# A change to a kernel

A Trainium2 kernel in raw Bass. Each change is traced through the code before it is run; then its result is given, and at the end why.

## The inputs

From the reference program:

~~~python
kernel_name = 'mk_seq_postln_d2_jaxref_r4_341c7e'
~~~

The reference program's inputs, by name, type and shape:

~~~text
L0_attn_x: float32 [4, 512, 512]
L0_attn_qk_w: float32 [512, 512]
L0_attn_vg_w: float32 [1024, 512]
L0_attn_o_w: float32 [512, 512]
L0_attn_a_w: float32 [16, 512]
L0_attn_b_w: float32 [16, 512]
L0_attn_b_bias: float32 [16]
L0_attn_beta_bias: float32 [16]
L0_attn_A_log: float32 [16]
L0_attn_dt_bias: float32 [16]
L0_attn_q_conv_w: float32 [256, 1, 4]
L0_attn_k_conv_w: float32 [256, 1, 4]
L0_attn_v_conv_w: float32 [512, 1, 4]
L0_ffn_gate_weight: float32 [8, 512]
L0_ffn_gate_up_weights: float32 [8, 704, 512]
L0_ffn_down_weights: float32 [8, 512, 352]
L0_ffn_shared_gate_up: float32 [1408, 512]
L0_ffn_shared_down: float32 [512, 704]
L1_attn_in_proj_w: float32 [2048, 512]
L1_attn_conv_w: float32 [1024, 4]
L1_attn_conv_b: float32 [1024]
L1_attn_x_proj_w: float32 [160, 1024]
L1_attn_dt_proj_w: float32 [1024, 128]
L1_attn_dt_proj_b: float32 [1024]
L1_attn_A_log: float32 [1024, 16]
L1_attn_D: float32 [1024]
L1_attn_out_proj_w: float32 [512, 1024]
L1_ffn_W_up: float32 [2048, 512]
L1_ffn_W_gate: float32 [2048, 512]
L1_ffn_W_down: float32 [512, 2048]
~~~

## The kernel

This version passes the check below. Parts that the changes do not touch are left out, as marked.

~~~python
from contextlib import ExitStack
import numpy as np
import concourse.bass as bass
from concourse import mybir
F32 = mybir.dt.float32
F32R = mybir.dt.float32r
BF16 = mybir.dt.bfloat16
U32 = mybir.dt.uint32
ALU = mybir.AluOpType
ACT = mybir.ActivationFunctionType
AX_X = mybir.AxisListType.X
ds = bass.ds
P = 128
B, T, D = 4, 512, 512
KT = D // P
NTOK = B * T
H, DK, DV = 16, 16, 32
CH = 16
NCH = T // CH
# ... lines 20 to 24 left out
E, FE = 8, 352
# ... lines 26 to 28 left out
SC = NC0 - EC
# ... lines 30 to 35 left out
DI, NS, DTR = 1024, 16, 128
NDT = DI // P
F1 = 2048
NC1 = F1 // P
# ... lines 40 to 43 left out
class Chain:
    def __init__(self, eng, sem, base=0):
        self.eng, self.sem, self.base, self.n = eng, sem, base, 0
    def link(self, ins):
        self.n += 1
        ins.then_inc(self.sem, 1)
        self.eng.wait_ge(self.sem, self.base + self.n)
def build(nc, a, out):
    ctx = ExitStack()
    with ctx:
# ... lines 54 to 60 left out
        def rview(at, size, pat=None, **kw):
# ... lines 62 to 81 left out
        txh = rview(17664, 2048, "p (k t) -> p k t", k=KT)
# ... lines 83 to 88 stand in the diff
        ar = sb("arena", [P, 47104])
        def view(at, size, pat=None, **kw):
            v = ar[:, at:at + size]
            return v.rearrange(pat, **kw) if pat else v
# ... lines 93 to 105 left out
        EX = 36864
# ... lines 107 to 115 left out
        KQX = view(EX, 4096, "p (s l w m) -> p s l w m", s=2, l=TL, w=2)
        KX, QX = KQX[:, :, :, 0], KQX[:, :, :, 1]
# ... lines 118 to 123 stand in the diff
        tA = tmpA[:].rearrange("p a t -> p (a t)")
        S = tA[:, 0:512].rearrange("p (s l v) -> p s l v", s=2, l=TL)
# ... lines 126 to 150 left out
        epsc = sb("epsc", [P, 4])
        onesd = sb("onesd", [P, P])
# ... lines 153 to 155 left out
        tsc = sb("tsc", [P, 24])
        negA = sb("negA", [H, 1])
        bb = sb("bb", [H, 1])
        psum = ctx.enter_context(nc.psum_tensor("psum", [P, 8, 512], F32))
# ... lines 160 to 169 left out
        m_in t_out t_in v_in pt_ok kx2_ok qx_ok tx_ok ax_ok kt_mm kdx_ok ks_mm r_ok tr_mm vn_ok st_mm
        s_ok o_mm o_ok osq_ok ostd_ok og_ok ms_mm kst_ok kst_mm xl_in on2 orv y_mm x_ok zr_out rl_out mk_ok sc_out gt_in0 gt_in1 ln_mean ln_c
# ... lines 172 to 179 stand in the diff
        base = {}
        def renew(new, old, at):
            s[new], base[new] = s[old], at
        def wait(eng, name, n):
            eng.wait_ge(s[name], base[name] + n)
        for new, old, at in (
# ... lines 186 to 188 left out
                ("bg_mm", "gt_d", 2 * B), ("bu_mm", "qs_ok", NQKV * B), ("bs_ok", "kx_ok", NCH), ("ba_ok", "kx2_ok", NCH),
                ("bt_mm", "qx_ok", NCH), ("bah_ok", "tx_ok", NCH), ("bal_ok", "ax_ok", NCH), ("bd_mm", "ks_mm", NCH),
# ... lines 191 to 197 stand in the diff
        lnrs = dec[:, 2:4].rearrange("p a t -> p (a t)")
# ... lines 199 to 203 left out
        gu = [view(at, 2 * D) for at in (25856, 26880, 27904, 28928, 29952, 30976)]
        dn = [view(at, D) for at in (29952, 30464, 30976, 31488, 32000, 32512)]
# ... lines 206 to 221 left out
        NT = NTOK // P
        hot = view(46080, 256, "p (i t e) -> p i t e", i=2, t=NT)
        both = view(46336, 128, "p (t e) -> p t e", t=NT)
# ... lines 225 to 236 left out
        cw = view(10496, 2048, "p (s w) -> p s w", s=2)
# ... lines 238 to 247 left out
        tgu = [view(at, 4096, "p (c w m) -> p c w m", c=4, w=2) for at in GU_AT]
        tdn = [view(at, 4096, "p (c m) -> p c m", c=8) for at in DN_AT]
        tg = view(8192, 2048, "p (c m) -> p c m", c=4)
        ts = view(10240, 1024, "p (s t) -> p s t", s=2)
        tu = view(11264, 1024, "p (s t) -> p s t", s=2)
        ta = view(12288, 1024, "p (s t) -> p s t", s=2)
# ... lines 254 to 273 left out
        def ln_act(act, q):
            square_act(act, q)
            root_act(act, q)
        def square_act(act, q):
            act.wait_ge(s["ln_c"], q + 1)
            nc.scalar.activation(lnsq, x[:, :, (q % B) * T:(q % B + 1) * T], ACT.Square).then_inc(s["ln_sq"], 1)
        def root_act(act, q):
            act.wait_ge(s["ln_var"], q + 1)
            nc.scalar.activation(lnstd, psum[:, 7], ACT.Sqrt, bias=epsc[:, 1:2]).then_inc(s["ln_std"], 1)
        def ln_dve(dve, q):
            center_dve(dve, q)
            scale_dve(dve, q)
        def center_dve(dve, q):
            v = nc.vector
            xb = x[:, :, (q % B) * T:(q % B + 1) * T]
            dve.wait_ge(s["ln_mean"], q + 1)
            v.tensor_tensor(xb, xb, psum[:, 7].unsqueeze(1).broadcast_to([P, KT, T]), ALU.subtract).then_inc(s["ln_c"], 1)
        def scale_dve(dve, q):
            root_inverse_dve(dve, q)
            apply_scale_dve(dve, q)
        def root_inverse_dve(dve, q):
            dve.wait_ge(s["ln_std"], q + 1)
            nc.vector.reciprocal(lnrs, lnstd).then_inc(s["ln_c2"], 1)
        def apply_scale_dve(dve, q):
            xb = x[:, :, (q % B) * T:(q % B + 1) * T]
            dve.wait_ge(s["ln_c2"], q + 1)
            nc.vector.tensor_tensor(xb, xb, lnrs.unsqueeze(1).broadcast_to([P, KT, T]), ALU.mult).then_inc(s["ln_done"], 1)
        def ln_pe(pe, q):
            mean_pe(pe, q)
            var_pe(pe, q)
        def mean_pe(pe, q):
            mm = nc.tensor.matmul
            pe.wait_ge(s["x_ok"], q + 1)
            xb = x[:, :, (q % B) * T:(q % B + 1) * T]
            for k in range(KT):
                ins = mm(psum[:, 7], onesd[:], xb[:, k], start=(k == 0), stop=(k == KT - 1))
            ins.then_inc(s["ln_mean"], 1)
        def var_pe(pe, q):
            mm = nc.tensor.matmul
            pe.wait_ge(s["ln_sq"], q + 1)
            for k in range(KT):
                ins = mm(psum[:, 7], onesd[:], lnsq[:, k], start=(k == 0), stop=(k == KT - 1))
            ins.then_inc(s["ln_var"], 1)
# ... lines 317 to 332 left out
        def moe_sync(sp):
# ... lines 334 to 381 left out
            store(NBLK - 1)
# ... lines 383 to 388 stand in the diff
        RING = 6
        bc_in = [(s["bc_in0"], 0), (s["bc_in1"], 0)] + [(s[f"f_gin{u}"], 16 * B * SC // 4) for u in range(4)]
# ... lines 391 to 408 stand in the diff
            def store_bc(b):
# ... lines 410 to 422 left out
            for b in range(B):
                for i in range(UN):
                    it = i // 4 if i % 4 == 0 else UN
                    if b and it < 3:
# ... lines 427 to 448 stand in the diff
            wait(pool, "rk_ini", 1)
# ... lines 450 to 455 left out
        def moe_pool(pool):
# ... lines 457 to 459 left out
            for t in range(NT):
                wait(pool, "xt_ok", t + 1)
                for i in range(2):
                    at = bass.IndirectOffsetOnAxis(ap=slot_i[:, i * NT + t:i * NT + t + 1], axis=0)
# ... lines 464 to 466 left out
            def fetch(b):
                for t in range(4):
                    for i in range(2):
                        c = i * NT + 4 * b + t
                        at = bass.IndirectOffsetOnAxis(ap=slot_i[:, c:c + 1], axis=0)
# ... lines 472 to 502 left out
            pool.sem_inc(s["t_act"], 2)
# ... lines 504 to 509 left out
                    nc.gpsimd.tensor_tensor(ta[:, u], ts[:, u], tu[:, u], ALU.mult).then_inc(s["t_act"], 1)
# ... lines 511 to 515 left out
            def silu(n):
                act.wait_ge(s["f_g"], n + 1)
                if n >= 2:
                    act.wait_ge(s["f_act"], n - 1)
                nc.scalar.activation(hs[pair(n)], psum[:, 4], ACT.Silu).then_inc(s["f_s"], 1)
            def round_h(n):
                act.wait_ge(s["f_act"], n + 1)
                if n >= 2:
                    act.wait_ge(s["f_du"], n - 1)
                cp(hah[pair(n)], ha[pair(n)]).then_inc(s["f_hh"], 1)
            def round_x(b):
                if b == 2:
                    wait(act, "bd_mm", 2 * (NBLK - 1))
                if b == 3:
                    wait(act, "wl_ok", 4 * NBLK)
                cp(xh[b], x[:, :, b * T:(b + 1) * T]).then_inc(s["xh_ok"], 1)
# ... lines 532 to 616 left out
        def scan_act(act):
# ... lines 618 to 630 left out
            def silu(b, c):
                act.wait_ge(s["c_ok"], 2 + NDT * b + c + 1)
                if b >= 2:
                    act.wait_ge(s["z_ok"], NDT * (b - 2) + c + 1)
                nc.scalar.activation(xs[:, b % 2, c], cacc[:, c % 2], ACT.Silu).then_inc(s["c_sil"], 1)
# ... lines 636 to 687 left out
            for b in range(B):
                nx = b + 1 if b + 1 < B else None
                for i in range(UN):
# ... lines 691 to 706 left out
                    if nx:
# ... lines 708 to 722 left out
# ... lines 723 to 772 stand in the diff
# ... lines 773 to 823 left out
            nc.vector.tensor_tensor(xb, xb, psum[:, 0:4], ALU.add).then_inc(s["x_ok"], 1)
        def moe_dve(dve, ch):
# ... lines 826 to 839 left out
                v.tensor_copy(dnh[pair(n)], dn[slot(n)]).then_inc(s["f_dh"], 1)
                dve.wait_ge(s["f_dh"], n + 1)
                v.tensor_tensor(dnl[pair(n)], dn[slot(n)], dnh[pair(n)].bitcast(F32), ALU.subtract).then_inc(s["f_ds"], 1)
# ... lines 843 to 848 left out
            def rest(n):
                dve.wait_ge(s["f_hh"], n + 1)
                if n >= 2:
                    dve.wait_ge(s["f_du"], n - 1)
                v.tensor_tensor(hal[pair(n)], ha[pair(n)], hah[pair(n)].bitcast(F32), ALU.subtract).then_inc(s["f_hl"], 1)
            def rest_x(b):
                dve.wait_ge(s["xh_ok"], b + 1)
                v.tensor_tensor(xl[b], x[:, :, b * T:(b + 1) * T], xh[b].bitcast(F32), ALU.subtract).then_inc(s["xl_ok"], 1)
# ... lines 857 to 892 left out
                v.tensor_tensor(xt, xt, psum[:, 6].rearrange("p (k m) -> p k m", k=KT), ALU.add).then_inc(s["x_ok"] if last else s["cx_ok"], 1)
# ... lines 894 to 927 left out
            for n in range(NA, NS2):
# ... lines 929 to 940 left out
                b, part = norm_of(n)
# ... lines 942 to 948 left out
        def residual_dve(dve, q):
            xb = x[:, :, (q % B) * T:(q % B + 1) * T]
            dve.wait_ge(s["y_mm"], q + 1)
# ... lines 952 to 957 stand in the diff
            dve.sem_inc(s["c_ok"], 2)
            dve.sem_inc(s["sc"], 4)
# ... lines 960 to 996 left out
            def gate(b, c):
                xc, yc = xs[:, b % 2, c], dt[:, b % 2, c]
                dve.wait_ge(s["ys_ok"], NDT * b + c + 1)
                v.scalar_tensor_tensor(out=yc, in0=xc, scalar=mamd[:, c:c + 1], in1=yc, op0=ALU.mult,
                                       op1=ALU.add).then_inc(s["y_ok"], 1)
# ... lines 1002 to 1014 stand in the diff
                    center_dve(dve, 2 * B - 1)
# ... lines 1016 to 1022 left out
            for b in range(B):
                nx = b + 1 if b + 1 < B else None
                for i in range(UN):
                    scan(b, i)
                    if b:
# ... lines 1028 to 1032 left out
                            times_dt(b, 1)
# ... lines 1034 to 1040 stand in the diff
                        if i == 28:
                            scale_dve(dve, 2 * B + b - 2)
                    if nx:
# ... lines 1044 to 1048 left out
                            softplus(nx, 0)
# ... lines 1050 to 1118 stand in the diff
                pe.wait_ge(s["rt_d"], b)
# ... lines 1120 to 1124 left out
        G_BANK, U_BANK = (4, 0), (5, 1)
# ... lines 1126 to 1139 left out
        def moe_pe(pe):
# ... lines 1141 to 1158 left out
            def down(n):
                b, i = divmod(n, SC)
                pe.wait_ge(s["f_ds"], n + 1)
                pe.wait_ge(s["f_hl"], n + 1)
                if i == 0:
                    if b:
                        wait(pe, "sx_ok", b)
                    else:
                        pe.wait_ge(s["x_ok"], B)
                if n == NA:
                    wait(pe, "bo_ok", NH)
                for m in range(KT):
                    wh, wl = (v[pair(n)][:, m * P:(m + 1) * P] for v in (dnh, dnl))
                    mm(psum[:, m], wh, hah[pair(n)], start=(i == 0), stop=False)
                    mm(psum[:, m], wh, hal[pair(n)], start=False, stop=False)
                    ins = mm(psum[:, m], wl, hah[pair(n)], start=False, stop=(i == SC - 1))
                ins.then_inc(s["f_du"], 1)
                if i == SC - 1:
                    pe.drain().then_inc(s["sh_mm"], 1)
# ... lines 1178 to 1285 left out
            for n in range(NA, NS2):
                b, part = norm_of(n)
# ... lines 1288 to 1301 left out
            pe.sem_inc(s["y_mm"], B)
        def scan_pe(pe):
# ... lines 1304 to 1310 stand in the diff
                    ins = mm(psum[:, bank], cw[:, n % 2, at:at + P], x[:, k, b * T:(b + 1) * T], start=(k == 0), stop=(k == KT - 1))
                ins.then_inc(s[done], 1)
                if c % 2:
                    pe.wait_ge(s[done], NDT * b + c + 1)
                    pe.sem_inc(s["cw_used"], 1)
# ... lines 1316 to 1352 left out
            def sums(b, i):
# ... lines 1354 to 1359 left out
                ins.then_inc(s["red_mm"], 1)
            def z_tile(b, c):
                if c < 2:
# ... lines 1363 to 1371 stand in the diff
                    if m == 0 and b:
                        pe.wait_ge(s["ln_std"], 2 * B + b)
                    if m == 1 and b + 2 < B:
# ... lines 1375 to 1380 stand in the diff
                    ins = mm(psum[:, OUT_BANK[m]], cw[:, n % 2, k * P:(k + 1) * P], dt[:, b % 2, k],
                             start=(k == 0), stop=(k == NDT - 1))
                if h:
                    ins.then_inc(s["cw_used"], 1)
                    pe.drain().then_inc(s["out_mm" if m < 3 else "y_mm"], 1)
# ... lines 1386 to 1398 left out
            for b in range(B):
                nx = b + 1 if b + 1 < B else None
                for i in range(UN):
                    sums(b, i)
                    if b:
                        if i % 2 and i < 2 * NDT:
                            z_tile(b - 1, i // 2)
# ... lines 1406 to 1411 stand in the diff
                        if i == 22:
                            var_pe(pe, 2 * B + b - 2)
                    if nx:
# ... lines 1415 to 1418 left out
                        if i in (44, 46):
# ... lines 1420 to 1476 stand in the diff
            for c in range(3):
                sp.dma_start(wproj[:, 4 * c:4 * c + 4], a["wproj"][:, 4 * c:4 * c + 4]).then_inc(s["wload"], 16)
# ... lines 1479 to 1510 left out
            sp.wait_ge(s["o_ok"], 2 + NCH)
            attn_post_sync(sp)
# ... lines 1513 to 1519 stand in the diff
            nc.gpsimd.memset(epsc[:, 0:1], EPS_L2).then_inc(s["ini"], 1)
            nc.gpsimd.memset(epsc[:, 1:2], EPS_LN).then_inc(s["ini"], 1)
            nc.gpsimd.memset(epsc[:, 2:3], EPS_RMS).then_inc(s["ini"], 1)
            nc.gpsimd.memset(onesd[:], 1.0 / D).then_inc(s["ini"], 1)
# ... lines 1524 to 1529 left out
            def expand(dst, src, i, done):
                nc.gpsimd.tensor_tensor(dst.rearrange("p l (h j) -> p l h j", h=8),
                                        src[:, :, ds(i * CH, CH)].unsqueeze(2).broadcast_to([P, TL, 8, CH]),
                                        bmask.unsqueeze(1).unsqueeze(3).broadcast_to([P, TL, 8, CH]),
                                        ALU.mult).then_inc(done, 1)
            with pool.Fori(0, NCH // 2) as half:
                for u in range(2):
                    c = 2 * half
# ... lines 1538 to 1543 stand in the diff
                    pool.wait_ge(s["kt_mm"], c + u + 1)
# ... lines 1545 to 1558 left out
        def _(act):
# ... lines 1560 to 1569 left out
            for b in range(B):
# ... lines 1571 to 1609 left out
                if b:
                    act.wait_ge(s["vt_out"], 16 * b)
                for i in range(4):
# ... lines 1613 to 1618 stand in the diff
                    act.wait_ge(s["ks_mm"], c + u + 1)
                    nc.scalar.copy(kst, psum[:, u, 0:HG * P].rearrange("p (g m) -> p g m", g=HG)).then_inc(s["kst_ok"], 1)
# ... lines 1621 to 1648 left out
        def _(dve):
# ... lines 1650 to 1654 left out
            dve.sem_inc(s["tl_ok"], 2)
# ... lines 1656 to 1729 left out
            for i in range(1, CH):
# ... lines 1731 to 1734 left out
# ... lines 1735 to 1740 stand in the diff
                                bmask.unsqueeze(1).unsqueeze(3).broadcast_to([P, TL, 8, CH]), ALU.mult).then_inc(done, 1)
            v.memset(S[:, 0], 0.0).then_inc(s["s_ok"], 1)
# ... lines 1743 to 1766 left out
            def gated(b):
                dve.wait_ge(s["og_ok"], b + 1)
                for j in range(4):
                    dve.wait_ge(s["ostd_ok"], 4 * b + j + 1)
# ... lines 1771 to 1776 stand in the diff
# ... lines 1777 to 1789 left out
        def _(pe):
# ... lines 1791 to 1796 left out
            pe.sem_inc(s["cw_used"], 2)
            pe.sem_inc(s["red_mm"], 4)
            pe.sem_inc(s["t_dn"], 4)
# ... lines 1800 to 1904 left out
            def mean_squares(b):
                pe.wait_ge(s["osq_ok"], b + 1)
                if b == 0:
                    pe.wait_ge(s["kdx_ok"], 1 + NCH)
                for j in range(4):
# ... lines 1910 to 1915 stand in the diff
# ... lines 1916 to 1970 left out
        np.eye(P, dtype=f), selk, selkT, bones, delta, smask, bmask, dl16, iota8, convw, hp,
# ... lines 1972 to 1982 left out
    gate = np.zeros((rows_all, D), f)
    up = np.zeros((rows_all, D), f)
    down = np.zeros((rows_all, D), f)
# ... lines 1986 to 2000 left out
    gu1 = np.stack([wu.reshape(NC1, P, KT, P), wg.reshape(NC1, P, KT, P)]).transpose(4, 1, 0, 3, 2).reshape(P, -1)
    dn1 = np.ascontiguousarray(wd.T).reshape(NC1, P, D).transpose(1, 0, 2).reshape(P, -1)
# ... lines 2003 to 2021 left out
~~~

## The check

Each version is built for the chip and then run in the instruction-level simulator with its race detector on. The run must end, and the outputs must be finite and agree with the reference within bounds. A version can fail by a data race, a semaphore race, a deadlock, NaN or inf, wrong values, a read of memory that it has not written, or a refusal by the build. The simulator fills memory that was never written with NaN and refuses most reads of bytes that still belong to an earlier tile. The race detector takes semaphore waits and drains, with what follows from them, as order. Queue order serves between TensorE's matmuls and transposes, except in the row-tile case below; on another engine it does not order a compute instruction's write after an earlier compute instruction's read, whatever the distance. It also counts as data races, when nothing orders them, two engines on one PSUM bank and 32-partition quadrant, reads included; two matmuls from different row tiles of one tiling mode into one bank and quadrant; and two Pool instructions in which different Q7 cores both read or both write the same 16 partitions, the cores being counted from each operand's start partition. A wait on an engine's compute instruction covers its earlier compute instructions. Most reads of SBUF or PSUM bytes last written under another tensor's name are refused, padding included.

## Change 1, to the kernel above

~~~diff
--- before.py
+++ after.py
@@ -83,6 +83,7 @@
         txl = rview(19712, 2048, "p (k t) -> p k t", k=KT)
         tah = [rview(25856 + 1024 * i, 512) for i in range(4)]
         tal = [rview(26368 + 1024 * i, 512) for i in range(4)]
+        GT_BANK = (4, 6)
         GU_AT, DN_AT = (13568, 21760, 29952, 34048), (38144, 42240)
         qgu = [rview(at, 4096, "p (c w m) -> p c w m", c=4, w=2) for at in GU_AT]
         qdn = [rview(at, 4096, "p (c m) -> p c m", c=8) for at in DN_AT]
@@ -118,6 +119,7 @@
         TX = view(EX + 4096, 2048, "p (s l m) -> p s l m", s=2, l=TL)
         AX_ = view(EX + 6144, 2048, "p (s l m) -> p s l m", s=2, l=TL)
         KDX = view(EX + 8192, 2048, "p (s l m) -> p s l m", s=2, l=TL)
+        absw = [view(EX + 2048 * i, 2048, "p (c m) -> p c m", c=4) for i in range(3)]
         tmpA = sb("tmpA", [P, 4, 512])
         dec = sb("dec", [P, 4, TL * NCH])
         bcol, nbg, gC, dcol = (dec[:, i].rearrange("p (l c) -> p l c", l=TL) for i in range(4))
@@ -172,8 +174,8 @@
         ln_c2 ln_sq ln_var ln_std ln_done out_done dvx lg_mm rt_d rt_a f_du f_g f_u
         f_s f_act xw_in cw_used c_mm c_first c_ok c_sil xp_mm xd_ok bc_out dt_mm dt_ok
         sp_a sp_d sp_f du_ok out_mm res_ok da_ok db_ok sc hc_ok red_mm ys_ok y_ok z_mm z_ok f_gh f_gs
-        f_dh f_ds f_hh f_hl xh_ok xl_ok tw_in th_ok tl_ok ab_ok sum_mm sc_ok tq_ok t_g t_u t_s
-        t_up t_act t_dn ach2 dch2 dch3""".split()
+        f_dh f_ds f_hh f_hl xh_ok xl_ok th_ok tl_ok ab_ok sum_mm sc_ok tq_ok t_g t_u t_s
+        t_up t_act t_dn ach2 dch2 dch3 ab_in0 ab_in1 ab_in2""".split()
         names += [f"f_gin{i}" for i in range(4)] + [f"f_din{i}" for i in range(4)] + ["cw_in0", "cw_in1"] + [f"bc_in{q}" for q in range(2)]
         names += [f"o_out{b}" for b in range(B)] + ["ol_in0", "ol_in1"]
         s = {n: sem(n) for n in names}
@@ -191,7 +193,8 @@
                 ("bo_ok", "r_ok", 2 + NCH), ("cm_a", "tr_mm", NCH), ("cm_ok", "vn_ok", NCH), ("pad_ok", "st_mm", NCH), ("ct_mm", "kst_ok", NCH),
                 ("cx_ok", "kst_mm", NCH),
                 ("w_in0", "m_in", 256), ("w_in1", "t_out", 128), ("xr_in0", "xload", 64),
-                ("xr_in1", "wload", 48), ("oo_out0", "g_out", 64), ("oo_out1", "vt_out", 64)):
+                ("xr_in1", "wload", 48), ("tg_in0", "ab_in0", 64), ("tg_in1", "ab_in1", 64), ("tg_in2", "ab_in2", 64),
+                ("tg_in3", "o_out0", 16), ("td_in0", "o_out1", 16), ("td_in1", "o_out2", 16), ("oo_out0", "g_out", 64), ("oo_out1", "vt_out", 64)):
             renew(new, old, at)
         lnsq = tmpA[:]
         lnstd = dec[:, 0:2].rearrange("p a t -> p (a t)")
@@ -383,6 +386,17 @@
             for n in range(NA + 2, NS2):
                 shared(n)
         OUT_BANK = (7, 4, 7, 6)
+        LAST_BANK = (2, 3, 0, 1)
+        Z_LAST = (20, 22, 44, 46, 54, 56, 59, 61)
+        Z_GATE = (24, 26, 48, 50, 58, 60)
+        NORM_AT = (3, 4, 6, 7, 8)
+        def norm_in(b, c, step):
+            if b == 0:
+                for q, more in ((3 * B - 2, 0), (3 * B - 1, 6)):
+                    if c == NORM_AT[step] + more:
+                        return q
+                return None
+            return 3 * B + b - 1 if c == NORM_AT[step] + 1 else None
         UN = 4 * NS
         def unit(i):
             return 2 * (i // NS), i % NS
@@ -391,18 +405,20 @@
         def wait_bc(eng, k):
             landed, base = bc_in[k % RING]
             eng.wait_ge(landed, base + 16 * (k // RING + 1))
-        def slot_of(kind, b):
+        def slot_of(kind, b, i):
             if kind == "x":
-                return 12 * b - 12 if b >= 2 else 4 * b
+                return (12 * b - 12 if b >= 2 else 4 * b) + i
             if kind == "z":
-                return 8 + 12 * b - 4 * (b == B - 1)
-            return 16 + 12 * b - 4 * (b == B - 2) - 8 * (b == B - 1)
+                return (36, 39, 42, 43)[i] if b == B - 1 else 8 + 12 * b + i
+            return (37, 38, 40, 41)[i] if b == B - 2 else 16 + 12 * b - 8 * (b == B - 1) + i
+        def gu1_part(c):
+            return a["gu1"][:, 1024 * c:1024 * c + 1024].rearrange("p (w m) -> p w m", w=2)
         def scan_sync(sp):
             wait(sp, "cm_ok", 3 * NT // 4)
             sp.dma_start(xpw, a["xpw"]).then_inc(s["xw_in"], 16)
             sp.dma_start(dtw, a["dtw"]).then_inc(s["xw_in"], 16)
             def load(kind, b, i):
-                n = slot_of(kind, b) + i
+                n = slot_of(kind, b, i)
                 sp.wait_ge(s["cw_used"], n + 1)
                 src = a["inw"][:, i + 4 * (kind == "z")] if kind != "out" else a["outw"][:, i]
                 sp.dma_start(cw[:, n % 2], src).then_inc(s[f"cw_in{n % 2}"], 16)
@@ -427,22 +443,38 @@
                         load("z", b - 1, it + 1)
                     if 3 <= it < 7 and b + 1 < B:
                         load("x", b + 1, it - 3)
-                    if b and it in (7, 8, 10, 11):
+                    if b == B - 1:
+                        if it in (3, 9, 13, 14):
+                            load("z", b, (3, 9, 13, 14).index(it))
+                        if it in (4, 7, 10, 11):
+                            load("out", b - 1, (4, 7, 10, 11).index(it))
+                        if it in (6, 7, 8, 9):
+                            c = it - 6
+                            if c == 0:
+                                sp.wait_ge(s["z_ok"], NDT * b)
+                            sp.dma_start(tgu[0][:, c], gu1_part(c)).then_inc(s["tg_in0"], 16)
+                    elif b and it in (7, 8, 10, 11):
                         load("out", b - 1, it - 7 - (it >= 10))
                     if it == 12 and b + 1 < B:
                         store_bc(b + 1)
-                    if it == 15:
+                    if it == 15 and b + 1 < B:
                         load("z", b, 0)
+                    if it == 15 and b == B - 1:
+                        sp.wait_ge(s["y_mm"], 2 * B + b)
+                        for c in range(4):
+                            sp.dma_start(tgu[1][:, c], gu1_part(4 + c)).then_inc(s["tg_in1"], 16)
                     if UN * b + i + RING - 1 < UN * B:
                         fill_bc(UN * b + i + RING - 1)
-            for i in range(1, 4):
-                load("z", B - 1, i)
             for i in range(4):
                 load("out", B - 1, i)
         def ternary_sync(sp):
-            for b in range(B):
+            for b in range(B - 1):
                 sp.wait_ge(s["ln_done"], 3 * B + b + 1)
                 sp.dma_start(out[:, :, b * T:(b + 1) * T], x[:, :, b * T:(b + 1) * T]).then_inc(s["out_done"], 16)
+            for i in range(2):
+                at = slice((B - 1) * T + 256 * i, (B - 1) * T + 256 * i + 256)
+                sp.wait_ge(s["ln_done"], 4 * B + i)
+                sp.dma_start(out[:, :, at], x[:, :, at]).then_inc(s["out_done"], 16)
         def route_consts_pool(pool):
             g = nc.gpsimd
             g.iota(tri, [[1, P]], base=0, channel_multiplier=-1, allow_small_or_imprecise_dtypes=True).then_inc(s["rk_ini"], 1)
@@ -723,50 +755,77 @@
                         if i == 62:
                             log_half(nx, 0)
                             dt_in(nx, 4)
-            act.wait_ge(s["red_mm"], 4 + UN * B)
-            for i in range(2):
-                act.dma_start(tdn[i].rearrange("p c m -> p (c m)"), a["dn1"][:, 4096 * i:4096 * i + 4096]).then_inc(s["tw_in"], 16)
-            for i in range(4):
-                act.dma_start(tgu[i].rearrange("p c w m -> p (c w m)"), a["gu1"][:, 4096 * i:4096 * i + 4096]).then_inc(s["tw_in"], 16)
             sums_out(B - 1, 3)
-            square_act(act, 3 * B - 2)
-            root_act(act, 3 * B - 2)
+            for t, part in (("dn", 0), ("gu", 2), ("gu", 3), ("dn", 1)):
+                to, name, done = (tdn, "dn1", "td_in") if t == "dn" else (tgu, "gu1", "tg_in")
+                act.dma_start(to[part].rearrange("p c m -> p (c m)" if t == "dn" else "p c w m -> p (c w m)"),
+                              a[name][:, 4096 * part:4096 * part + 4096]).then_inc(s[f"{done}{part}"], 16)
+        def weight_sums_act(act):
+            def load(j):
+                w, h = divmod(j, 4)
+                if w < 2:
+                    src = a["gu1"].rearrange("p (h c w m) -> p h w c m", h=4, c=4, w=2)[:, h, w]
+                else:
+                    src = a["dn1"][:, 2048 * h:2048 * h + 2048].rearrange("p (c m) -> p c m", c=4)
+                act.dma_start(absw[j % 3], src).then_inc(s[f"ab_in{j % 3}"], 16)
+            act.wait_ge(s["m_in"], 256)
+            for j in range(3):
+                load(j)
+            for j in range(12):
+                act.wait_ge(s[f"ab_in{j % 3}"], 16 * (j // 3 + 1))
+                nc.scalar.activation(absw[j % 3], absw[j % 3], ACT.Abs, accum_out=tsc[:, j:j + 1]).then_inc(s["ab_ok"], 1)
+                act.wait_ge(s["ab_ok"], j + 1)
+                if j + 3 < 12:
+                    load(j + 3)
         def ternary_act(act):
             act.sem_inc(s["t_s"], 1)
             act.sem_inc(s["t_up"], 1)
-            act.wait_ge(s["tw_in"], 16 * 6)
-            for w in range(3):
-                for h in range(4):
-                    m = tgu[h][:, :, w] if w < 2 else tdn[h // 2][:, 4 * (h % 2):4 * (h % 2) + 4]
-                    nc.scalar.activation(tg, m, ACT.Abs, accum_out=tsc[:, 4 * w + h:4 * w + h + 1]).then_inc(s["ab_ok"], 1)
-                    act.wait_ge(s["ab_ok"], 4 * w + h + 1)
-            ln_act(act, 3 * B - 1)
-            act.wait_ge(s["sc_ok"], 1)
-            def evac(n, u):
+            def silu(n):
                 act.wait_ge(s["t_act"], n + 1)
                 act.wait_ge(s["t_g"], n + 1)
-                nc.scalar.activation(ts[:, u % 2], psum[:, 4], ACT.Silu, scale=tsc[:, 15:16]).then_inc(s["t_s"], 1)
+                nc.scalar.activation(ts[:, n % 2], psum[:, GT_BANK[n % 2]], ACT.Silu, scale=tsc[:, 15:16]).then_inc(s["t_s"], 1)
+            def up(n):
                 act.wait_ge(s["t_u"], n + 1)
-                nc.scalar.activation(tu[:, u % 2], psum[:, 5], ACT.Identity, scale=tsc[:, 16:17]).then_inc(s["t_up"], 1)
+                nc.scalar.activation(tu[:, n % 2], psum[:, 5], ACT.Identity, scale=tsc[:, 16:17]).then_inc(s["t_up"], 1)
+            def round_h(n):
                 act.wait_ge(s["t_act"], n + 3)
                 act.wait_ge(s["t_dn"], n + 1)
-                nc.scalar.copy(tah[u], ta[:, u % 2]).then_inc(s["th_ok"], 1)
+                nc.scalar.copy(tah[n % 4], ta[:, n % 2]).then_inc(s["th_ok"], 1)
+            def round_x(b, i):
+                k = slice(2 * i, 2 * i + 2)
+                nc.scalar.copy(txh[:, k], x[:, k, b * T:(b + 1) * T]).then_inc(s["xh_ok"], 1)
+            act.wait_ge(s["z_ok"], NDT * B)
+            act.wait_ge(s["ln_done"], 2 * B + 1)
+            round_x(0, 0)
+            round_x(0, 1)
             for b in range(B):
-                act.wait_ge(s["y_mm"], 3 * B)
-                act.wait_ge(s["ln_done"], 2 * B + b + 1)
-                if b:
-                    act.wait_ge(s["t_u"], NC1 * b)
-                nc.scalar.copy(txh, x[:, :, b * T:(b + 1) * T]).then_inc(s["xh_ok"], 1)
-                for c in range(4):
-                    evac(NC1 * b + c, c)
-                    if c == 2 and b:
-                        square_act(act, 3 * B + b - 1)
-                    if c == 3 and b:
-                        root_act(act, 3 * B + b - 1)
-                with act.Fori(1, NC1 // 4) as h:
-                    for u in range(4):
-                        evac(NC1 * b + 4 * h + u, u)
-            ln_act(act, 4 * B - 1)
+                for c in range(NC1):
+                    n = NC1 * b + c
+                    silu(n)
+                    if c:
+                        round_h(n - 1)
+                    q = norm_in(b, c, 1)
+                    if q is not None:
+                        square_act(act, q)
+                    up(n)
+                    q = norm_in(b, c, 3)
+                    if q is not None:
+                        root_act(act, q)
+                if b + 1 < B:
+                    act.wait_ge(s["ln_done"], 2 * B + b + 2)
+                    round_x(b + 1, 0)
+                round_h(NC1 * b + NC1 - 1)
+                if b + 1 < B:
+                    round_x(b + 1, 1)
+            q = 4 * B - 1
+            for i in range(2):
+                half = slice(256 * i, 256 * i + 256)
+                act.wait_ge(s["ln_c"], q + 1 + i)
+                nc.scalar.activation(lnsq[:, :, half], x[:, :, q % B * T + 256 * i:q % B * T + 256 * i + 256], ACT.Square).then_inc(s["ln_sq"], 1)
+            for i in range(2):
+                half = slice(256 * i, 256 * i + 256)
+                act.wait_ge(s["ln_var"], q + 1 + i)
+                nc.scalar.activation(lnstd[:, half], psum[:, 7 - i, 0:256], ACT.Sqrt, bias=epsc[:, 1:2]).then_inc(s["ln_std"], 1)
         def route_dve(dve, b, ch):
             v = nc.vector
             tb = slice(4 * b, 4 * b + 4)
@@ -952,6 +1011,14 @@
             nc.vector.tensor_tensor(xb, xb, psum[:, 0:4], ALU.add).then_inc(s["x_ok"], 1)
             dve.wait_ge(s["x_ok"], q + 1)
             ln_dve(dve, q)
+        def residual_tile(dve, b, m):
+            xb = x[:, m, b * T:(b + 1) * T]
+            if m < 3:
+                dve.wait_ge(s["out_mm"], 3 * b + m + 1)
+            else:
+                dve.wait_ge(s["y_mm"], 2 * B + b + 1)
+            bank = OUT_BANK[m] if b < B - 1 else LAST_BANK[m]
+            nc.vector.tensor_tensor(xb, xb, psum[:, bank], ALU.add).then_inc(s["res_ok" if m < 3 else "x_ok"], 1)
         def scan_dve(dve):
             v = nc.vector
             ch = Chain(dve, s["dch2"])
@@ -1002,13 +1069,6 @@
                 dve.wait_ge(s["y_ok"], NDT * b + c + 1)
                 dve.wait_ge(s["z_mm"], NDT * b + c + 1)
                 v.tensor_tensor(yc, yc, psum[:, 4 + c % 2], ALU.mult).then_inc(s["z_ok"], 1)
-            def residual_tile(b, m):
-                xb = x[:, m, b * T:(b + 1) * T]
-                if m < 3:
-                    dve.wait_ge(s["out_mm"], 3 * b + m + 1)
-                else:
-                    dve.wait_ge(s["y_mm"], 2 * B + b + 1)
-                v.tensor_tensor(xb, xb, psum[:, OUT_BANK[m]], ALU.add).then_inc(s["res_ok" if m < 3 else "x_ok"], 1)
             for c in range(NDT):
                 conv(0, c)
                 if c == 2:
@@ -1034,7 +1094,9 @@
                         if i % 2 and 5 <= i < 5 + 2 * NDT:
                             gate(b - 1, i // 2 - 2)
                         if i in (38, 42, 53, 56):
-                            residual_tile(b - 1, (38, 42, 53, 56).index(i))
+                            residual_tile(dve, b - 1, (38, 42, 53, 56).index(i))
+                    if b == B - 1 and i in Z_GATE:
+                        gate(b, Z_GATE.index(i))
                     if b >= 2:
                         if i == 19:
                             center_dve(dve, 2 * B + b - 2)
@@ -1050,69 +1112,98 @@
                         if i == 63:
                             times_dt(nx, 0)
             times_c(UN * B - 1)
-            for c in range(NDT):
+            for c in range(len(Z_GATE), NDT):
                 gate(B - 1, c)
-                if c == 3:
-                    center_dve(dve, 3 * B - 2)
-                if c == 6:
-                    scale_dve(dve, 3 * B - 2)
-            for m in range(KT):
-                residual_tile(B - 1, m)
-        def ternary_dve(dve):
+        def scales_dve(dve, ch):
             v = nc.vector
-            ch = Chain(dve, s["dch3"])
             dve.wait_ge(s["sum_mm"], 1)
             mean = tsc[:, 12:15]
             ch.link(v.tensor_reduce(mean, psum[:, 7, 0:12].rearrange("p (w h) -> p w h", h=4), AX_X, ALU.add))
             ch.link(v.tensor_scalar(mean, mean, D / (F1 * D), EPS_T, ALU.mult, ALU.add))
             ch.link(v.tensor_scalar(tsc[:, 15:18], mean, -1.0, None, ALU.mult))
             ch.link(v.tensor_scalar(tsc[:, 18:21], mean, 0.5, None, ALU.mult))
-            ch.link(v.tensor_scalar(tsc[:, 21:24], mean, -0.5, None, ALU.mult))
-            dve.sem_inc(s["sc_ok"], 1)
-            center_dve(dve, 3 * B - 1)
+            v.tensor_scalar(tsc[:, 21:24], mean, -0.5, None, ALU.mult).then_inc(s["sc_ok"], 1)
+        def ternary_dve(dve):
+            v = nc.vector
+            ch = Chain(dve, s["dch3"])
             def quantise(w, h):
                 m = tgu[h][:, :, w] if w < 2 else tdn[h // 2][:, 4 * (h % 2):4 * (h % 2) + 4]
                 q = qgu[h][:, :, w] if w < 2 else qdn[h // 2][:, 4 * (h % 2):4 * (h % 2) + 4]
+                if w < 2:
+                    wait(dve, f"tg_in{h}", 64 if h < 2 else 16)
+                else:
+                    wait(dve, f"td_in{h // 2}", 16)
                 ch.link(v.tensor_scalar(tg, m, tsc[:, 18 + w:19 + w], None, ALU.is_gt))
                 v.scalar_tensor_tensor(out=q, in0=m, scalar=tsc[:, 21 + w:22 + w], in1=tg, op0=ALU.is_lt, op1=ALU.subtract
                                        ).then_inc(s["tq_ok"], 1)
                 nq[0] += 1
                 dve.wait_ge(s["tq_ok"], nq[0])
             nq = [0]
-            for h in range(4):
-                for w in range(3):
-                    quantise(w, h)
-                if h == 0:
-                    dve.wait_ge(s["xh_ok"], B + 1)
-                    v.tensor_tensor(txl, x[:, :, 0:T], txh.bitcast(F32), ALU.subtract).then_inc(s["xl_ok"], 1)
-                if h == 1:
-                    scale_dve(dve, 3 * B - 1)
-            def rest(n, u):
+            def rest(n):
+                u = n % 4
                 dve.wait_ge(s["th_ok"], n + 1)
                 v.tensor_tensor(tal[u], ta[:, u % 2], tah[u].bitcast(F32), ALU.subtract).then_inc(s["tl_ok"], 1)
+            def rest_x(b, i):
+                k = slice(2 * i, 2 * i + 2)
+                dve.wait_ge(s["xh_ok"], B + 2 * b + i + 1)
+                v.tensor_tensor(txl[:, k], x[:, k, b * T:(b + 1) * T], txh[:, k].bitcast(F32), ALU.subtract).then_inc(s["xl_ok"], 1)
             def residual(b):
                 q = 3 * B + b
                 xb = x[:, :, b * T:(b + 1) * T]
                 dve.wait_ge(s["y_mm"], q + 1)
                 v.scalar_tensor_tensor(out=xb, in0=psum[:, 0:4], scalar=tsc[:, 17:18], in1=xb, op0=ALU.mult,
                                        op1=ALU.add).then_inc(s["x_ok"], 1)
+            quantise(0, 0)
+            quantise(1, 0)
+            rest_x(0, 0)
+            rest_x(0, 1)
+            residual_tile(dve, B - 1, 0)
+            quantise(0, 1)
+            residual_tile(dve, B - 1, 1)
+            quantise(1, 1)
+            residual_tile(dve, B - 1, 2)
+            quantise(2, 0)
+            residual_tile(dve, B - 1, 3)
+            later = ((2, 1), (0, 2), (1, 2), (0, 3), (1, 3), (2, 2), (2, 3))
             for b in range(B):
-                if b:
-                    dve.wait_ge(s["xh_ok"], B + b + 1)
-                    v.tensor_tensor(txl, x[:, :, b * T:(b + 1) * T], txh.bitcast(F32), ALU.subtract).then_inc(s["xl_ok"], 1)
-                    residual(b - 1)
-                for u in range(4):
-                    rest(NC1 * b + u, u)
-                    if b and u == 2:
-                        center_dve(dve, 3 * B + b - 1)
-                if b:
-                    scale_dve(dve, 3 * B + b - 1)
-                with dve.Fori(1, NC1 // 4) as h:
-                    for u in range(4):
-                        rest(NC1 * b + 4 * h + u, u)
-            residual(B - 1)
-            dve.wait_ge(s["x_ok"], 4 * B)
-            ln_dve(dve, 4 * B - 1)
+                for c in range(NC1):
+                    n = NC1 * b + c
+                    if b and c == 1:
+                        residual(b - 1)
+                    if c:
+                        rest(n - 1)
+                    if b == 0 and c < len(later):
+                        quantise(*later[c])
+                    q = norm_in(b, c, 0)
+                    if q is not None:
+                        center_dve(dve, q)
+                    q = norm_in(b, c, 3)
+                    if q is not None:
+                        root_inverse_dve(dve, q)
+                    q = norm_in(b, c, 4)
+                    if q is not None:
+                        apply_scale_dve(dve, q)
+                if b + 1 < B:
+                    rest_x(b + 1, 0)
+                rest(NC1 * b + NC1 - 1)
+                if b + 1 < B:
+                    rest_x(b + 1, 1)
+            q = 4 * B - 1
+            for i in range(2):
+                xb, half = x[:, :, q % B * T + 256 * i:q % B * T + 256 * i + 256], slice(256 * i, 256 * i + 256)
+                dve.wait_ge(s["y_mm"], 4 * B + i)
+                v.scalar_tensor_tensor(out=xb, in0=psum[:, 0:4, half], scalar=tsc[:, 17:18], in1=xb, op0=ALU.mult,
+                                       op1=ALU.add).then_inc(s["x_ok"], 1)
+            for i in range(2):
+                xb = x[:, :, q % B * T + 256 * i:q % B * T + 256 * i + 256]
+                dve.wait_ge(s["ln_mean"], q + 1 + i)
+                v.tensor_tensor(xb, xb, psum[:, 7 - i, 0:256].unsqueeze(1).broadcast_to([P, KT, 256]), ALU.subtract).then_inc(s["ln_c"], 1)
+            for i in range(2):
+                xb, half = x[:, :, q % B * T + 256 * i:q % B * T + 256 * i + 256], slice(256 * i, 256 * i + 256)
+                dve.wait_ge(s["ln_std"], q + 1 + i)
+                v.reciprocal(lnrs[:, half], lnstd[:, half]).then_inc(s["ln_c2"], 1)
+                dve.wait_ge(s["ln_c2"], q + 1 + i)
+                v.tensor_tensor(xb, xb, lnrs[:, half].unsqueeze(1).broadcast_to([P, KT, 256]), ALU.mult).then_inc(s["ln_done"], 1)
         def logits_pe(pe, b):
             pe.wait_ge(s["ln_done"], b + 1)
             if b:
@@ -1304,7 +1395,7 @@
             mm = nc.tensor.matmul
             pe.wait_ge(s["xw_in"], 32)
             def proj(kind, b, c, bank, done):
-                n = slot_of(kind, b) + c // 2
+                n = slot_of(kind, b, c // 2)
                 pe.wait_ge(s[f"cw_in{n % 2}"], 16 * (n // 2 + 1))
                 for k in range(KT):
                     at = ((c % 2) * KT + k) * P
@@ -1363,9 +1454,25 @@
                     pe.wait_ge(s["dt_ok"], 2 + NDT * min(b + 2, B))
                 else:
                     pe.wait_ge(s["z_ok"], NDT * b + c - 1)
+                if b == B - 1 and c == 2:
+                    pe.wait_ge(s["res_ok"], 3 * (B - 2) + 2)
                 proj("z", b, c, 4 + c % 2, "z_mm")
+            def output_last(m):
+                b, n = B - 1, slot_of("out", B - 1, m)
+                pe.wait_ge(s[f"cw_in{n % 2}"], 16 * (n // 2 + 1))
+                if m == 0:
+                    pe.wait_ge(s["z_ok"], NDT * b + NDT - 2)
+                if m == 2:
+                    pe.wait_ge(s["ys_ok"], NDT * B)
+                for k in range(NDT):
+                    if m == 0 and k == NDT - 2:
+                        pe.wait_ge(s["z_ok"], NDT * B)
+                    ins = mm(psum[:, LAST_BANK[m]], cw[:, n % 2, k * P:(k + 1) * P], dt[:, b % 2, k],
+                             start=(k == 0), stop=(k == NDT - 1))
+                ins.then_inc(s["cw_used"], 1)
+                pe.drain().then_inc(s["out_mm" if m < 3 else "y_mm"], 1)
             def output(b, m, h):
-                n = slot_of("out", b) + m
+                n = slot_of("out", b, m)
                 if h == 0:
                     pe.wait_ge(s["z_ok"], NDT * (b + 1))
                     pe.wait_ge(s[f"cw_in{n % 2}"], 16 * (n // 2 + 1))
@@ -1375,6 +1482,8 @@
                         pe.wait_ge(s["c_ok"], 2 + NDT * (b + 3))
                     if m == 2:
                         pe.wait_ge(s["res_ok"], 3 * b + 1)
+                    if m == 1 and b == B - 2:
+                        pe.wait_ge(s["z_ok"], NDT * (B - 1) + 1)
                     if m == 3:
                         pe.wait_ge(s["xd_ok"], 2 * min(b + 3, B))
                 for k in range(4 * h, 4 * h + 4):
@@ -1406,6 +1515,8 @@
                         if i in out_at:
                             o = out_at.index(i)
                             output(b - 1, o // 2, o % 2)
+                    if b == B - 1 and i in Z_LAST:
+                        z_tile(b, Z_LAST.index(i))
                     if b >= 2:
                         if i == 15:
                             mean_pe(pe, 2 * B + b - 2)
@@ -1420,57 +1531,76 @@
                             xdt_part(nx, (i - 44) // 2)
                         if i in (52, 54, 57, 61):
                             dt_tiles(nx, 2 * (52, 54, 57, 61).index(i))
-            for c in range(NDT):
-                z_tile(B - 1, c)
-                if c == 1:
-                    mean_pe(pe, 3 * B - 2)
-                if c == 5:
-                    var_pe(pe, 3 * B - 2)
             for m in range(KT):
-                for h in range(2):
-                    output(B - 1, m, h)
+                output_last(m)
         def ternary_pe(pe):
             mm = nc.tensor.matmul
-            pe.wait_ge(s["x_ok"], 3 * B)
-            pe.wait_ge(s["ab_ok"], 12)
-            mm(psum[:, 7, 0:12], onesd[:], tsc[:, 0:12], start=True, stop=True).then_inc(s["sum_mm"], 1)
-            pe.wait_ge(s["sc_ok"], 1)
-            mean_pe(pe, 3 * B - 1)
-            var_pe(pe, 3 * B - 1)
             for b in range(B):
-                pe.wait_ge(s["xl_ok"], B + b + 1)
                 def down(c):
                     pe.wait_ge(s["tl_ok"], NC1 * b + c + 3)
                     if b == 0 and c % 4 == 0:
-                        pe.wait_ge(s["tq_ok"], 3 * (c // 4) + 3)
+                        pe.wait_ge(s["tq_ok"], (5, 6, 11, 12)[c // 4])
+                    if c == 0:
+                        pe.wait_ge(s["x_ok"], 3 * B + b)
                     for m in range(KT):
                         w = qdn[c // 8][:, c % 8, m * P:(m + 1) * P]
                         mm(psum[:, m], w, tah[c % 4], start=(c == 0), stop=False)
                         ins = mm(psum[:, m], w, tal[c % 4], start=False, stop=(c == NC1 - 1))
                     ins.then_inc(s["t_dn"], 1)
+                def down_halves(cs):
+                    for c in cs:
+                        pe.wait_ge(s["tl_ok"], NC1 * b + c + 3)
+                    for i in range(2):
+                        half = slice(256 * i, 256 * i + 256)
+                        for c in cs:
+                            for m in range(KT):
+                                w = qdn[c // 8][:, c % 8, m * P:(m + 1) * P]
+                                mm(psum[:, m, half], w, tah[c % 4][:, half], start=False, stop=False, skip_group_check=True)
+                                mm(psum[:, m, half], w, tal[c % 4][:, half], start=False, stop=(c == NC1 - 1), skip_group_check=True)
+                        pe.drain().then_inc(s["y_mm"], 1)
                 for c in range(NC1):
                     n = NC1 * b + c
                     if b == 0 and c % 4 == 0:
-                        pe.wait_ge(s["tq_ok"], 3 * (c // 4) + 2)
-                    for w, done, free in ((0, "t_g", "t_s"), (1, "t_u", "t_up")):
-                        pe.wait_ge(s[free], n + 1)
+                        pe.wait_ge(s["tq_ok"], (2, 4, 8, 10)[c // 4])
+                    for w, bank in ((0, GT_BANK[c % 2]), (1, 5)):
+                        if w == 0 and n >= 2:
+                            pe.wait_ge(s["t_s"], n)
+                        if w == 1:
+                            pe.wait_ge(s["t_up"], n + 1)
                         for k in range(KT):
+                            if c == 0 and w == 0 and k % 2 == 0:
+                                pe.wait_ge(s["xl_ok"], B + 2 * b + k // 2 + 1)
                             wt = qgu[c // 4][:, c % 4, w, k * P:(k + 1) * P]
-                            mm(psum[:, 4 + w], wt, txh[:, k], start=(k == 0), stop=False)
-                            ins = mm(psum[:, 4 + w], wt, txl[:, k], start=False, stop=(k == KT - 1))
-                        ins.then_inc(s[done], 1)
-                    if c == 2:
-                        pe.wait_ge(s["x_ok"], 3 * B + b)
+                            mm(psum[:, bank], wt, txh[:, k], start=(k == 0), stop=False)
+                            ins = mm(psum[:, bank], wt, txl[:, k], start=False, stop=(k == KT - 1))
+                        ins.then_inc(s[("t_g", "t_u")[w]], 1)
                     if c >= 2:
                         down(c - 2)
-                    if c == 3 and b:
-                        mean_pe(pe, 3 * B + b - 1)
-                    if c == 4 and b:
-                        var_pe(pe, 3 * B + b - 1)
-                down(NC1 - 2)
-                down(NC1 - 1)
-                pe.drain().then_inc(s["y_mm"], 1)
-            ln_pe(pe, 4 * B - 1)
+                    q = norm_in(b, c, 0)
+                    if q is not None:
+                        mean_pe(pe, q)
+                    q = norm_in(b, c, 2)
+                    if q is not None:
+                        var_pe(pe, q)
+                if b + 1 < B:
+                    down(NC1 - 2)
+                    down(NC1 - 1)
+                    pe.drain().then_inc(s["y_mm"], 1)
+                else:
+                    down_halves((NC1 - 2, NC1 - 1))
+            q = 4 * B - 1
+            for i in range(2):
+                pe.wait_ge(s["x_ok"], q + 1 + i)
+                if i:
+                    pe.wait_ge(s["t_s"], 1 + NC1 * B)
+                for k in range(KT):
+                    ins = mm(psum[:, 7 - i, 0:256], onesd[:], x[:, k, q % B * T + 256 * i:q % B * T + 256 * i + 256], start=(k == 0), stop=(k == KT - 1))
+                ins.then_inc(s["ln_mean"], 1)
+            for i in range(2):
+                pe.wait_ge(s["ln_sq"], q + 1 + i)
+                for k in range(KT):
+                    ins = mm(psum[:, 7 - i, 0:256], onesd[:], lnsq[:, k, 256 * i:256 * i + 256], start=(k == 0), stop=(k == KT - 1))
+                ins.then_inc(s["ln_var"], 1)
         @block.sync
         def _(sp):
             sp.dma_start(cst[:], a["cst"]).then_inc(s["consts"], 16)
@@ -1513,7 +1643,7 @@
             moe_sync(sp)
             scan_sync(sp)
             ternary_sync(sp)
-            sp.wait_ge(s["out_done"], 16 * B)
+            sp.wait_ge(s["out_done"], 16 * (B + 1))
         @block.gpsimd
         def _(pool):
             ch = Chain(pool, s["pch"])
@@ -1538,6 +1668,7 @@
                     pool.wait_ge(s["g1_mm"], c + u + 1)
                     expand(KX[:, u], KQ[:, 0], c + u, s["kx_ok"])
             pool.wait_ge(s["g1_mm"], 2 + NCH)
+            pool.wait_ge(s["ab_ok"], 12)
             with pool.Fori(0, NCH // 2) as half:
                 for u in range(2):
                     c = 2 * half
@@ -1613,6 +1744,7 @@
                     act.wait_ge(s["g_mm"], 8 * b + 4 + i + 1)
                     nc.scalar.copy(vtok[:, :, i * P:(i + 1) * P],
                                    psum[:, 4 + i % 2].rearrange("p (t c) -> p t c", t=4)).then_inc(s["g_free"], 1)
+            weight_sums_act(act)
             with act.Fori(0, NCH // 2) as half:
                 for u in range(2):
                     c = 2 * half
@@ -1735,6 +1867,7 @@
                 ch.link(v.tensor_reduce(PT[:, 0:i, :, i].rearrange("p j l -> p l j"), t, AX_X, ALU.add, negate=True))
             dve.sem_inc(s["pt_ok"], 1)
             dve.wait_ge(s["t_in"], 16)
+            dve.wait_ge(s["ab_ok"], 12)
             def expand(dst, src, i, done):
                 v.tensor_tensor(dst.rearrange("p l (h j) -> p l h j", h=8),
                                 src[:, :, ds(i * CH, CH)].unsqueeze(2).broadcast_to([P, TL, 8, CH]),
@@ -1771,6 +1904,7 @@
                     v.reciprocal(ostd[:, j], ostd[:, j]).then_inc(s["orv"], 1)
                     dve.wait_ge(s["orv"], 4 * b + j + 1)
                     v.tensor_tensor(ot[:, b % 2, j], ostd[:, j], gl[:, b % 2, j], ALU.mult).then_inc(s["on2"], 1)
+            scales_dve(dve, ch)
             gated(0)
             for b in range(B):
                 if b + 1 < B:
@@ -1910,6 +2044,9 @@
                     if 4 * b + j >= 2:
                         pe.wait_ge(s["ostd_ok"], 4 * b + j - 1)
                     mm(psum[:, 4 + j % 2], bones, osq[:, j], start=True, stop=True).then_inc(s["ms_mm"], 1)
+            pe.wait_ge(s["ab_ok"], 12)
+            pe.wait_ge(s["s_ok"], 1 + NCH)
+            mm(psum[:, 7, 0:12], onesd[:], tsc[:, 0:12], start=True, stop=True).then_inc(s["sum_mm"], 1)
             mean_squares(0)
             for b in range(B):
                 if b + 1 < B:
~~~

### Trace

Step 1. Hunks in order, no judgement.
- Names: `GT_BANK = (4, 6)`, `absw` (three 2048-word views at EX, EX+2048, EX+4096); `tw_in` goes, `ab_in0..2` come; renewals `tg_in*`, `td_in*`.
- Scan tables: `LAST_BANK`, `Z_LAST`, `Z_GATE`, `NORM_AT`, `norm_in`; `slot_of(kind, b, i)`.
- `scan_sync`: new cw order for the last block, early `tgu[0]`, `tgu[1]`. `ternary_sync`: last block stored in halves.
- ACT: other weight loads, `weight_sums_act`, a new `ternary_act`.
- DVE: `residual_tile` moved out, early gates, `scales_dve`, a new `ternary_dve`, halves at the end.
- PE: z tiles of the last block inside the scan, `output_last`, banks 4/6 for the gate product, `down_halves`, split final norm.
- Blocks: out_done `16 * (B + 1)`; `ab_ok` 12 waits on Pool, DVE, PE; the sum matmul in bank 7 before `mean_squares(0)`.

Step 2. absw. It covers EX..EX+6144, that is KX, QX and TX. ACT loads after `m_in` 256; Pool's second loop and DVE's expand wait for `ab_ok` 12. Load j+3 is issued after `act.wait_ge(s["ab_ok"], j + 1)`, so slot j%3 is free; each ab_in counts 4 × 16 = 64, the base of its renewal. The source `[:, h, w]` is 4 × 512 = 2048 words, as is the dn1 slice. Whether m_in 256 follows the last read of KX depends on lines left out.

Step 3. Scales. tsc columns 0..11 are written by ACT, and PE waits `ab_ok` 12. DVE waits `sum_mm`; the last write, tsc[21:24], has no DVE wait of its own, but the later `dve.wait_ge(s["orv"], ...)` is on a later DVE instruction and covers it. ACT no longer waits `sc_ok`; it waits `t_g`, which follows `tq_ok`, which follows the scales. Bank 7's earlier users in the attention are left out.

Step 4. cw slots, B = 4. x: 0-3, 4-7, 12-15, 24-27. z: 8-11, 20-23, 32-35, then 36, 39, 42, 43. out: 16-19, 28-31, then 37, 38, 40, 41, then 44-47. Every slot 0..47 occurs once. SP in the last block: it 0-2 gives 33-35, it 3 gives 36, it 4 gives 37, it 7 gives 38, it 9 gives 39, it 10 gives 40, it 11 gives 41, it 13 gives 42, it 14 gives 43: increasing. Slot 41 at i=44 needs slot 39 used, at PE i=46; bc is filled through 48 by then, so nothing blocks.

Step 5. z tiles of block 3. Can z_tile(3,0) into bank 4 meet gate(2,6)? Its only wait is `dt_ok` 34. It is issued after sums(3,20), and gate(2,7) sits at DVE i=19, before scan(3,20). The wait in sums is left out; a sum of unit 20 must follow that scan. z_tile(3,2) waits `res_ok` 8, which is residual_tile(2,1), the last read of bank 4, and z_ok 25. output(2,1) in bank 4 waits z_ok 25, gate(3,0). Gates 4 and 5 at DVE i=58, 60 need z tiles at PE i=54, 56; z tile 6 at 59 needs gate 4 at 58. No cycle.

Step 6. output_last. m=0 takes bank 2 after z_ok 30; k=6 waits z_ok 32; m=2 takes bank 0 after ys_ok 32. Which banks hold the last sums is left out. residual_tile waits out_mm 10, 11, 12 and y_mm 12, each sent by a drain.

Step 7. Early weights. tgu[0] at 13568 waits z_ok 24; tgu[1] at 21760 waits y_mm 11: 8 before the scan plus blocks 0..2. Both fit, going by the waits. txh waits z_ok 32. tah at 25856 and ts at 10240 (over cw) come after t_g 1, which PE sends after output_last, so cw and dt are read by then.

Step 8. Quantise counts. Order (0,0)1 (1,0)2 (0,1)3 (1,1)4 (2,0)5 (2,1)6 (0,2)7 (1,2)8 (0,3)9 (1,3)10 (2,2)11 (2,3)12. PE waits 2, 4, 8, 10 for gate/up and 5, 6, 11, 12 for down: each equals the count of the later part it needs.

Step 9. Ternary loop. Gate product n≥2 waits t_s ≥ n; the initial 1 plus silu 0..n-2 is n, so the bank is read out. round_h(n) waits t_dn n+1: initial 4 plus down(n-4), right for four slots. Norm q=10: mean at PE c=3, centre at DVE 3, square at ACT 4, var at PE 6, root at ACT 7. Can mean_pe(11) at c=9 overwrite bank 7 under the root? PE has waited `t_up` ≥ 10, which covers up(8), issued after the root. Closed.
The residual of b-1 at DVE c=1 waits y_mm 13, 14, 15, and down(0) of the next block waits x_ok 13, 14, 15 before touching banks 0-3. In these blocks the read and the writes are thus kept apart.

Step 10. The last block: does the same hold in `down_halves((14, 15))`? y_mm stands at 12 + 3 = 15. For i=0, PE runs c=14, 15 and m=0..3 into `psum[:, m, 0:256]`, then `pe.drain().then_inc(s["y_mm"], 1)` makes 16. For i=1 it goes straight on to `psum[:, m, half]` with half = 256..512, m=0..3, the same four banks, all 128 partitions. Between that drain and the next matmul there is no wait of any kind: the tl_ok waits stand before the i loop.
DVE, after rest(63), reaches `dve.wait_ge(s["y_mm"], 4 * B + i)`, i=0, value 16, and issues scalar_tensor_tensor with `in0=psum[:, 0:4, half]`, half = 0..256. That reads banks 0-3 while the 16 matmuls of i=1 write banks 0-3. The columns are disjoint, but a bank is 512 fp32 columns, so both halves lie in one bank and one quadrant. The Trainium skill's PSUM page says that TensorE writing and VectorE reading one bank × quadrant at once collide even at disjoint columns.
Could anything order them? The DVE read follows drain 0; the i=1 matmuls follow it as well, in PE order; neither waits for the other. PE's next wait on DVE is x_ok 16, after drain 1. The pair is unordered.

Step 11. The rest of the tail. The final norm uses separate banks, `psum[:, 7 - i, 0:256]`, bank 7 and bank 6, with t_s 65 before bank 6. Counts: x_ok 16, 17; ln_mean 16, 17; ln_done 16, 17; five stores make 80. `skip_group_check=True` covers the split group; its matmuls have start=False on bits already set, so they accumulate. The norm is kept apart by bank, unlike the down product.

Step 12. Weighing. Values and counts come out right and no cycle of waits was found. Hidden lines leave some doubt about bank 7 in the attention and banks 2/3 at the scan's end. The finding in step 10 holds on every schedule, since no semaphore joins the DVE read of banks 0-3 to the second-half matmuls. The forecast is a PSUM bank conflict reported as a data race.

Verdict before the run: it fails with a data race (chance of passing: 5 in 100).

### Result

The version failed with a data race.

~~~text
PsumBankConflict: PSUM bank conflict (core 0): DVE READ(psum) and the earlier PE WRITE(psum) both use PSUM bank 0, partitions 0-31, and nothing orders them: the earlier instruction is PE instruction #8016 and engine DVE is only synchronized with PE instructions through #8007.
Prior Instruction I-19452 :  PE Matmult out=[dt.float32@psum_set+256:[[4096, 128], [1, 256]]] in=[dt.float32r@r46_set+256:[[512, 128], [1, 256]], dt.float32r@r56_set+3584:[[4096, 128], [1, 128]]] start_tensor_calc=False stop_tensor_calc=False tile_size=(128, 128) tile_position=(0, 0) 
Current Instruction I-11343 : DVE TensorScalarPtr wait:S[y_mm]>=16 out=[dt.float32@arena_set+1536:[[47104, 128], [2048, 4], [1, 256]]] in=[dt.float32@psum_set:[[4096, 128], [512, 4], [1, 256]], dt.float32@tsc_set+17:[[24, 128], [1, 1]], dt.float32@arena_set+1536:[[47104, 128], [2048, 4], [1, 256]]] op0=AluOpType.mult reverse0=False op1=AluOpType.add reverse1=False apply_transpose=False is_tensor_scalar_addr=False is_scalar_tensor_tensor=True is_tensor_tensor_scan=False negate_second_output=False  update:S[x_ok]++1
~~~

## Trying a fix

Step 10 found this fault: PE #8016 is a second-half matmul of `down_halves` in bank 0, and the DVE read is the first-half residual, ordered only through #8007 by `y_mm` 16. PE must wait for that read, which raises `x_ok` to 16.

~~~diff
--- before.py
+++ after.py
@@ -1553,4 +1553,6 @@
                     for i in range(2):
                         half = slice(256 * i, 256 * i + 256)
+                        if i:
+                            pe.wait_ge(s["x_ok"], 4 * B)
                         for c in cs:
                             for m in range(KT):
~~~

`x_ok` stands at 15 after three residuals of this phase, and the first-half residual makes it 16. That residual needs only `y_mm` 16, sent by the first drain, so no cycle arises. The second residual needs `y_mm` 17, which now follows the new wait, so `x_ok` 17 cannot come early. The final norm uses banks 7 and 6. What remains is a later fault in the tail that the first report hid. Chance of passing: 88 in 100.

The patched version stopped with an error in the simulator.

~~~text
RuntimeError: Attempt to read from psum tensor psum but that data is in the middle of an accumulation group. 
~~~

### A second try, on top of the first

The first fault is gone, and another that it hid now shows. The message names neither instruction nor bank; likely it is the tail residual, which reads `psum[:, 0:4, half]` at `y_mm` 16. `down(0)` opens each group with start=True over 512 columns. `down_halves` gives its stop=True only under `skip_group_check=True`, so by the message the group that `down(0)` opened is still open at that read. One repair is to close the group without the skip before any read. Starting each half as its own group would clear the bank's written bits under the other half. So the last block must use `down(14)` and `down(15)`, as blocks 0 to 2 do, with one drain making `y_mm` 16. The split product is the fault; residual, norm and stores stay in halves.

~~~diff
--- before.py
+++ after.py
@@ -1192,5 +1192,5 @@
             for i in range(2):
                 xb, half = x[:, :, q % B * T + 256 * i:q % B * T + 256 * i + 256], slice(256 * i, 256 * i + 256)
-                dve.wait_ge(s["y_mm"], 4 * B + i)
+                dve.wait_ge(s["y_mm"], 4 * B)
                 v.scalar_tensor_tensor(out=xb, in0=psum[:, 0:4, half], scalar=tsc[:, 17:18], in1=xb, op0=ALU.mult,
                                        op1=ALU.add).then_inc(s["x_ok"], 1)
@@ -1548,17 +1548,4 @@
                         ins = mm(psum[:, m], w, tal[c % 4], start=False, stop=(c == NC1 - 1))
                     ins.then_inc(s["t_dn"], 1)
-                def down_halves(cs):
-                    for c in cs:
-                        pe.wait_ge(s["tl_ok"], NC1 * b + c + 3)
-                    for i in range(2):
-                        half = slice(256 * i, 256 * i + 256)
-                        if i:
-                            pe.wait_ge(s["x_ok"], 4 * B)
-                        for c in cs:
-                            for m in range(KT):
-                                w = qdn[c // 8][:, c % 8, m * P:(m + 1) * P]
-                                mm(psum[:, m, half], w, tah[c % 4][:, half], start=False, stop=False, skip_group_check=True)
-                                mm(psum[:, m, half], w, tal[c % 4][:, half], start=False, stop=(c == NC1 - 1), skip_group_check=True)
-                        pe.drain().then_inc(s["y_mm"], 1)
                 for c in range(NC1):
                     n = NC1 * b + c
@@ -1585,10 +1572,7 @@
                     if q is not None:
                         var_pe(pe, q)
-                if b + 1 < B:
-                    down(NC1 - 2)
-                    down(NC1 - 1)
-                    pe.drain().then_inc(s["y_mm"], 1)
-                else:
-                    down_halves((NC1 - 2, NC1 - 1))
+                down(NC1 - 2)
+                down(NC1 - 1)
+                pe.drain().then_inc(s["y_mm"], 1)
             q = 4 * B - 1
             for i in range(2):
~~~

Each group in banks 0 to 3 now closes over all 512 columns before `y_mm` reaches 16, and both residual halves wait for 16. After that drain PE writes only banks 7 and 6, so the removed `x_ok` wait is not needed. `down(15)` waits `tl_ok` 66, which is 2 plus 64 rests. The two extra `t_dn` increments have no later waiter. The remaining risk lies in the split norm, which no run has shown passing. Chance of passing: 86 in 100.

The patched version passed the check.

The run confirms that the full-width product ends both reports and that the split residual, norm and stores pass; it was not run on a chip. The patch cures the fault by removing the unordered pair. It gives up the overlap of the first-half residual with the second-half matmuls. The first try's "PE must wait for that read" is too strong: the patched version has no such wait. The second try's "must use `down(14)` and `down(15)`" is too strong as well: by the bank rule, a product finished and handed over bank by bank would also keep the reader and the writer apart. Which read stopped the first try's run stays inferred.

## Why change 1 failed

The bank and quadrant rule decides the race; it stands in the check's text and on the Trainium skill's PSUM page. Before the change, PE sent one drain after all of `down`, and the next block's writes waited for `x_ok`.

The second report follows a simulator rule: PSUM may not be read in the middle of an accumulation group. `skip_group_check=True` on the matmuls did not free the reader from it. The full-width stop of `down(15)` comes before the drain in the patched version, as it did before the change.

The same skill page allows a synchronised read of a partial sum on hardware, so the second report alone does not show harm on a chip. The race would do harm there: the page measures a TensorE write against a VectorE read of one bank and quadrant, disjoint columns included, as `PSUM_COLLISION`, with readers mostly getting wrong data. This kernel on a chip: not run.

The trace in hindsight. The forecast was right. Step 10 decided it: its counts of `y_mm` and of the 16 matmuls hold. Step 11 rightly saw that the final norm is split by bank, unlike the down product.

Step 11 went too far with "`skip_group_check=True` covers the split group". The matmuls do accumulate, but with the race ordered by the first try, the simulator refused a read in the middle of a group. The trace named no such second fault.

One statement in step 5 is too strong: `dt_ok` 34 is not the only wait of z_tile(3,0), since `proj` also waits `cw_in0` for slot 36. The extra wait only adds order, so it cannot bring z_tile(3,0) and gate(2,6) together. The slot order, the quantise counts 5, 6, 11, 12, `t_up` 10 and `res_ok` 8 recount correctly.

Steps 2, 3 and 6 left doubts resting on omitted lines (readers of KX before `m_in` 256, bank 7 in the attention, the banks of the last sums), and step 5 relied on the unseen wait in `sums`. The patched version keeps those parts and passed, so the check finds nothing there.

To carry over. When a result is handed over in pieces so that the reader starts early, check that each piece ends on a PSUM bank or quadrant boundary, or that a wait orders the read against the writes of the other pieces: column halves of one bank still collide while TensorE writes the other half. Check also that the accumulation group is closed before the simulator meets a read of it.
